# Layer 0: the loads of the sorted rows move from the sync engine's queue to the scalar engine's queue

A Trainium2 kernel in raw Bass, reviewed for correctness before it was run.

## The reference

~~~python
import numpy as np
import jax
import jax.numpy as jnp
def _softmax(x, axis=-1):
    return jax.nn.softmax(x, axis=axis)
def _gelu(x):
    return jax.nn.gelu(x, approximate=True)
def _silu(x):
    return jax.nn.silu(x)
def _sigmoid(x):
    return jax.nn.sigmoid(x)
def _layernorm(x, axis=-1, eps=1e-05):
    m = jnp.mean(x, axis=axis, keepdims=True)
    v = jnp.var(x, axis=axis, keepdims=True)
    return (x - m) / jnp.sqrt(v + eps)
def _scatter_add(tgt, idx, src, axis=0):
    return tgt.at[idx].add(src)
def _segment_sum(src, seg, n):
    return jax.ops.segment_sum(src, seg, n)
kernel_name = 'mk_gnn_resnorm_d2_gnn_r32_3bfae3'
def setup_inputs(seed: int=0):
    np.random.seed(seed)
    _w = jnp.asarray
    def _rec_inputs():
        import jax
        import jax.numpy as jnp
        _gk = jax.random.key(seed)
        x = -0.0003713 + 1 * jax.random.normal(jax.random.fold_in(_gk, 1), (3125, 128), jnp.float32)
        _s = jax.random.randint(jax.random.fold_in(_gk, 2), (25000,), 0, 3125, jnp.int32)
        _d = jax.random.randint(jax.random.fold_in(_gk, 3), (25000,), 0, 3125, jnp.int32)
        _loop = jnp.arange(3125, dtype=jnp.int32)
        src = jnp.concatenate([_s, _d, _loop])
        dst = jnp.concatenate([_d, _s, _loop])
        _o = jnp.argsort(dst, stable=True)
        src = src[_o]
        dst = dst[_o]
        edge_attr_128 = -5.16925e-05 + 1.00005 * jax.random.normal(jax.random.fold_in(_gk, 11), (53125, 128), jnp.float32)
        return (x, src, dst, edge_attr_128)
    x, src, dst, edge_attr_128 = _rec_inputs()
    def _L0_gnn_setup():
        import jax, jax.numpy as jnp
        import numpy as np
        N_NODES = 3125
        N_EDGES = 50000
        D = 128
        D_OUT = 128
        key = jax.random.key(seed)
        k1, k2, k3, k4 = jax.random.split(key, 4)
        x = jax.random.normal(k1, (N_NODES, D), dtype=jnp.float32)
        edge_index = jax.random.randint(k2, (2, N_EDGES), 0, N_NODES, dtype=jnp.int64)
        W = jax.random.normal(k3, (2 * D, D_OUT), dtype=jnp.float32) * 0.05
        b = jax.random.normal(k4, (D_OUT,), dtype=jnp.float32) * 0.05
        return {'x': x, 'edge_index': edge_index, 'W': W, 'b': b}
    _L0_gnn_all = _L0_gnn_setup()
    _L0_gnn_in = {k: v for k, v in _L0_gnn_all.items() if k in ('W', 'b')}
    del _L0_gnn_all
    def _L1_gnn_setup():
        import jax, jax.numpy as jnp
        import numpy as np
        N = 50000
        E = 25000
        D = 128
        H = 4
        C = 32
        NEG_SLOPE = 0.2
        key = jax.random.key(seed)
        ks = jax.random.split(key, 10)
        s = 1.0 / np.sqrt(D)
        return {'x': jax.random.normal(ks[0], (N, D), jnp.float32), 'edge_index': jax.random.randint(ks[1], (2, E), 0, N, dtype=jnp.int32), 'edge_attr': jax.random.normal(ks[2], (E, D), jnp.float32), 'W_l': jax.random.normal(ks[3], (D, H * C), jnp.float32) * s, 'b_l': jnp.zeros((H * C,), jnp.float32), 'W_r': jax.random.normal(ks[4], (D, H * C), jnp.float32) * s, 'b_r': jnp.zeros((H * C,), jnp.float32), 'W_e': jax.random.normal(ks[5], (D, H * C), jnp.float32) * s, 'att': jax.random.normal(ks[6], (H, C), jnp.float32) * (1.0 / np.sqrt(C)), 'bias': jnp.zeros((H * C,), jnp.float32)}
    _L1_gnn_all = _L1_gnn_setup()
    _L1_gnn_in = {k: v for k, v in _L1_gnn_all.items() if k in ('W_l', 'b_l', 'W_r', 'b_r', 'W_e', 'att', 'bias')}
    del _L1_gnn_all
    return {'x': x, 'src': src, 'dst': dst, 'edge_attr_128': edge_attr_128, 'L0_gnn_W': _L0_gnn_in['W'], 'L0_gnn_b': _L0_gnn_in['b'], 'L1_gnn_W_l': _L1_gnn_in['W_l'], 'L1_gnn_b_l': _L1_gnn_in['b_l'], 'L1_gnn_W_r': _L1_gnn_in['W_r'], 'L1_gnn_b_r': _L1_gnn_in['b_r'], 'L1_gnn_W_e': _L1_gnn_in['W_e'], 'L1_gnn_att': _L1_gnn_in['att'], 'L1_gnn_bias': _L1_gnn_in['bias']}
def reference(x, src, dst, edge_attr_128, L0_gnn_W, L0_gnn_b, L1_gnn_W_l, L1_gnn_b_l, L1_gnn_W_r, L1_gnn_b_r, L1_gnn_W_e, L1_gnn_att, L1_gnn_bias):
    import jax
    import jax.numpy as jnp
    def _L0_gnn_ref(x, edge_index, W, b):
        import jax, jax.numpy as jnp
        import numpy as np
        N_NODES = 3125
        N_EDGES = 50000
        D = 128
        D_OUT = 128
        row, col = (edge_index[0], edge_index[1])
        n = x.shape[0]
        agg = jax.ops.segment_sum(x[col], row, num_segments=n)
        deg = jax.ops.segment_sum(jnp.ones((row.shape[0],), dtype=x.dtype), row, num_segments=n)
        agg = agg / (deg[:, None] + 1e-06)
        h = jnp.concatenate([x, agg], axis=1)
        return jax.nn.relu(h @ W + b)
    def _L1_gnn_ref(x, edge_index, edge_attr, W_l, b_l, W_r, b_r, W_e, att, bias):
        import jax, jax.numpy as jnp
        import numpy as np
        N = 50000
        E = 25000
        D = 128
        H = 4
        C = 32
        NEG_SLOPE = 0.2
        n = x.shape[0]
        src, dst = (edge_index[0], edge_index[1])
        loop_sum = jax.ops.segment_sum(edge_attr, dst, num_segments=n)
        cnt = jax.ops.segment_sum(jnp.ones((src.shape[0],), x.dtype), dst, num_segments=n)
        loop_attr = loop_sum / jnp.maximum(cnt, 1.0)[:, None]
        loop_idx = jnp.arange(n, dtype=src.dtype)
        src_f = jnp.concatenate([src, loop_idx])
        dst_f = jnp.concatenate([dst, loop_idx])
        ea_f = jnp.concatenate([edge_attr, loop_attr], axis=0)
        x_l = (x @ W_l + b_l).reshape(n, H, C)
        x_r = (x @ W_r + b_r).reshape(n, H, C)
        e = (ea_f @ W_e).reshape(-1, H, C)
        s = jax.nn.leaky_relu(x_l[src_f] + x_r[dst_f] + e, negative_slope=NEG_SLOPE)
        alpha = jnp.einsum('ehc,hc->eh', s, att)
        amax = jax.ops.segment_max(alpha, dst_f, num_segments=n)
        ex = jnp.exp(alpha - amax[dst_f])
        denom = jax.ops.segment_sum(ex, dst_f, num_segments=n)
        alpha = ex / denom[dst_f]
        msg = x_l[src_f] * alpha[:, :, None]
        out = jax.ops.segment_sum(msg, dst_f, num_segments=n)
        return out.reshape(n, H * C) + bias
    edge_index = jnp.stack([src, dst])
    x = _layernorm(x + _L0_gnn_ref(x, edge_index, L0_gnn_W, L0_gnn_b), axis=-1)
    x = _layernorm(x + _L1_gnn_ref(x, edge_index, edge_attr_128, L1_gnn_W_l, L1_gnn_b_l, L1_gnn_W_r, L1_gnn_b_r, L1_gnn_W_e, L1_gnn_att, L1_gnn_bias), axis=-1)
    return x
_drawn_inputs = setup_inputs
def setup_inputs(seed=0):
    import zlib
    import numpy as np
    out = dict(_drawn_inputs(seed))
    spreads = {'L1_gnn_b_l': (0.0, 0.1), 'L1_gnn_b_r': (0.0, 0.77), 'L1_gnn_bias': (0.0, 0.1)}
    factors = {}
    for name, (base, spread) in spreads.items():
        noise = np.random.default_rng([zlib.crc32(name.encode()), seed]).standard_normal(out[name].shape)
        drawn = base * np.exp(spread * noise) if base else spread * noise
        out[name] = jnp.asarray(drawn.astype(out[name].dtype))
    for name, factor in factors.items():
        out[name] = (out[name] * factor).astype(out[name].dtype)
    return out
~~~

## The kernel before

This version passed the check below.

Parts that the change does not touch are left out, as marked.

~~~python
from contextlib import ExitStack
import concourse.bass as bass
from concourse import mybir
F32 = mybir.dt.float32
BF16 = mybir.dt.bfloat16
I32 = mybir.dt.int32
I16 = mybir.dt.int16
ALU = mybir.AluOpType
ACT = mybir.ActivationFunctionType
AX = mybir.AxisListType
P = 128
BANK = 512
U = 4
B = 6
B2 = 8
BIG = 2.0 ** 100
SLOPE = 0.2
LN_EPS = 1e-5
DEG_EPS = 1e-6
ROWW = 132
class Shapes:
    def __init__(self, n_nodes, n_edges, heads):
# ... lines 23 to 29 left out
        self.GS, self.NG = B * U, 19
        self.T2 = -(-self.CR * self.TE // P)
        self.K2 = self.T2 + self.NT - 1
        assert self.T * self.TE == n_edges and self.CR * self.CC == self.T
        assert self.K >= self.T + self.NT - 1 and self.K % (B * U) == 0
        assert self.GS * self.NG == self.K and self.GS * heads <= P
        assert self.K2 % U == 0 and self.CR % 5 == 0
def repeat(ap, dim, n):
    shape = list(ap.shape)
    shape.insert(dim, n)
    return ap.unsqueeze(dim).broadcast_to(shape)
class Steps:
    def __init__(self, sem):
        self.sem, self.n = sem, 0
    def inc(self, instruction):
        instruction.then_inc(self.sem, 1)
        self.n += 1
        return self.n
def numbers(nc, engine, table, first, count, top):
    _, values = nc.values_load_multi_w_load_instructions(
        table[0:1, bass.ds(first, count)], engines=[engine.engine], min_val=0, max_val=top,
        skip_runtime_bounds_check_because="prepare() bounds the tables' numbers")
    return values
def passes(engine, count, body):
# ... lines 54 to 56 left out
def wait_before(engine, sem, value):
    if not (isinstance(value, int) and value <= 0):
        engine.wait_ge(sem, value)
def numbers_before(nc, engine, table, i, count, top, lag):
    if isinstance(i, int):
        return [None] * lag + list(numbers(nc, engine, table, 0, count - lag, top))
    return numbers(nc, engine, table, i * count - lag, count, top)
def block_numbers_before(nc, engine, table, i, top):
    if isinstance(i, int):
        values = numbers(nc, engine, table, 0, (B - 1) * U, top)
        return [None] + [values[b * U:(b + 1) * U] for b in range(B - 1)]
    values = numbers(nc, engine, table, i * (B * U) - U, B * U, top)
    return [values[b * U:(b + 1) * U] for b in range(B)]
def clear_window(pe, m, ps, width):
# ... lines 71 to 76 left out
def slot_flags(dve, g, m, step):
    def link(ins):
        dve.wait_ge(step.sem, step.inc(ins))
    K, NG, GS, H = g.K, g.NG, g.GS, g.H
# ... lines 81 to 92 left out
    step.inc(dve.tensor_scalar(m.met[:], repeat(joined[:, :, 0], 2, H), 0.0, -1.0, ALU.is_equal, ALU.mult))
    step.inc(dve.tensor_scalar(m.begun[:], joined[:, :, 0], 0.0, None, ALU.is_equal))
    step.inc(dve.tensor_copy(m.whole_ends[:, 0, :], whole[:, :, 0]))
    step.inc(dve.tensor_copy(m.whole_ends[:, 1, :], whole[:, :, GS - 1]))
    link(dve.memset(m.first[0:1, :].rearrange("o (g s) -> o g s", g=NG)[:, :, 0], 1.0))
PHASES = ("buckets", "totals", "starts", "first pair", "pairs", "chunk 1", "chunk 2", "chunk 3", "chunk 4", "place", "window",
          "placed")
def layer0(nc, g, m, a):
    CR, CC, TE, K, NT, T = g.CR, g.CC, g.TE, g.K, g.NT, g.T
    NB = K // U
    K2, T2, NP = g.K2, g.T2, g.CC
    G2 = K2 // U
    CH = CR // 5
    AHEAD, RINGS = 4, 3
    OFF = 2.0 ** 17
    ready = [min(-(-(CR * (p + 1) + NT - 1) // U), NB) for p in range(NP)]
    when = []
    for p in range(NP - 1):
        when += [ready[p] + AHEAD + q * (CR // U) // G2 for q in range(G2)]
    tail = max(NB, when[-1] + 1)
    when += [tail + q for q in range(G2)]
    END = when[-1] + 2
    phase_at = {(CR // U * (p - 1) + 1 + k, name): p for p in range(1, NP) for k, name in enumerate(PHASES)}
    windows = [slice(CR * p, CR * (p + 1) if p < NP - 1 else K) for p in range(NP)]
    ROWS = NP * T2 * P
    def gathers(s):
        return [q for q, at in enumerate(when) if at == s]
    with ExitStack() as ctx:
        def sb(name, shape, dt=F32):
            return ctx.enter_context(nc.sbuf_tensor(name, shape, dt))
        def sem(name):
            return ctx.enter_context(nc.semaphore(name))
        def psum(name, shape):
            return ctx.enter_context(nc.psum_tensor(name, shape, F32))
# ... lines 127 to 158 left out
        begun_b = sb("begun_b", [NT, K2])
        iota_t2 = sb("iota_t2", [1, NP * K2])
        bucket_row = sb("bucket_row", [1, K2])
        place = sb("place", [TE, CR])
# ... lines 163 to 167 left out
        row = [sb(f"row{b}", [P, U, ROWW]) for b in range(B)]
        row_in = [sb(f"row_in{b}", [P, U, ROWW]) for b in range(B2)]
        onehot_s = [sb(f"onehot_s{b}", [P, U, P]) for b in range(RINGS)]
        away = sb("away_s", [P, U])
# ... lines 172 to 181 left out
        ps_g = psum("ps_g", [P, U, BANK // 2])
        loaded, weights_in, cleared = sem("loaded"), sem("weights_in"), sem("cleared")
        preset = sem("preset")
        dve_sem = sem("dve_step")
# ... lines 186 to 191 left out
        in_bucket_ready, total_found, total_copied, counts_found, start_ready, base_ready = (
            sem("in_bucket_ready"), sem("total_found"), sem("total_copied"), sem("counts_found"), sem("start_ready"),
            sem("base_ready"))
        first_found_p, begun_ready, pairs_found, pairs_ready = (
            sem("first_found_p"), sem("begun_ready"), sem("pairs_found"), sem("pairs_ready"))
        chunk_summed, chunk_placed, place_turned, place_copied, window_found, placed = (
            sem("chunk_summed"), sem("chunk_placed"), sem("place_turned"), sem("place_copied"), sem("window_found"),
            sem("placed"))
        attr_in = [sem(f"attr_in{b}") for b in range(B)]
        row_out = [sem(f"row_out{b}") for b in range(B)]
        row_back = [sem(f"row_back{b}") for b in range(B2)]
        apart_ready, onehot_ready, turned, turned_copied, spread_done, row_copied, meta_ready = (
            sem("apart_0_ready"), sem("onehot_ready"), sem("turned"), sem("turned_copied"), sem("spread_done"),
            sem("row_copied"), sem("meta_ready"))
        attr_summed, attr_added = sem("attr_summed"), sem("attr_added")
        away_found, onehot_s_ready, src_summed, src_added = (
            sem("away_found"), sem("onehot_s_ready"), sem("src_summed"), sem("src_added"))
        block = ctx.enter_context(nc.Block())
        step = Steps(dve_sem)
        MAIN = (NT - 1) * P
        COUNTED, ZEROED, PRESET = 8, 10, 13 + 2 * B
        FIRST_AT = 14
        CHUNK_BANKS = [ps_c, ps_x, ps_t, ps_g[:, 0:2, :].rearrange("p a w -> p (a w)"),
                       ps_a[:, 0:2, :].rearrange("p a w -> p (a w)")]
        steps = range(END)
        def scattered(engine, blocks):
            for b in range(B):
                n = len(range(b, blocks, B))
                if n:
                    engine.wait_ge(row_out[b], 16 * U * n)
        def sum_bank(q):
            return ps_a if q >= (NP - 1) * G2 and q % 2 else ps_g
        @block.sync
        def _(sp):
            sp.dma_start(src_i[:], a["src"].rearrange("(c r e) -> r c e", c=CC, r=CR)).then_inc(loaded, 16)
            sp.dma_start(dst_i[:], a["dst"].rearrange("(c r e) -> r c e", c=CC, r=CR)).then_inc(loaded, 16)
            ends = a["dst"].rearrange("(t e) -> t e", e=TE)[:, TE - 1:TE]
            sp.wait_ge(preset, 1)
            sp.dma_start(prev_i[1:CR, 0:1], ends[0:CR - 1], allow_slow_non_contiguous=True).then_inc(loaded, 16)
            for c in range(1, CC):
                sp.dma_start(prev_i[:, c:c + 1], ends[c * CR - 1:(c + 1) * CR - 1],
                             allow_slow_non_contiguous=True).then_inc(loaded, 16)
            sp.wait_ge(preset, ZEROED)
            for p in range(NP):
                sp.dma_start(m.sorted_rows[(p + 1) * T2 - 1], zero).then_inc(cleared, 16)
            for dst, src in (
                (m.x[:, 0:NT - 1, :], a["x"][0:MAIN].rearrange("(n p) d -> p n d", p=P)),
                (m.x[0:g.LAST, NT - 1, :], a["x"][MAIN:g.N]),
                (m.w0[:], a["W0"].rearrange("(c p) d -> p c d", p=P)),
                (m.w_lr[:, 0, :], a["W_l"]), (m.w_lr[:, 1, :], a["W_r"]), (m.w_e[:], a["W_e"]),
                (m.rows[0:1, 0, :], a["b0"].unsqueeze(0)), (m.rows[0:1, 1, :], a["b_l"].unsqueeze(0)),
                (m.rows[0:1, 2, :], a["b_r"].unsqueeze(0)),
                (m.rows[0:1, 3, :], a["att"].rearrange("h c -> (h c)").unsqueeze(0)),
                (m.rows[0:1, 4, :], a["bias"].unsqueeze(0)),
            ):
                sp.dma_start(dst, src).then_inc(weights_in, 16)
            def load_rows(q):
                if q % G2 == 0:
                    scattered(sp, ready[q // G2])
                    sp.wait_ge(cleared, 16 * NP)
                    sp.wait_ge(pairs_ready, q // G2 + 1)
                if q >= B2:
                    sp.wait_ge(src_summed, q - B2 + 1)
                tiles = numbers(nc, sp, m.tile2_i, q * U, U, NP * T2 - 1)
                for u in range(U):
                    sp.dma_start(row_in[q % B2][:, u, :], m.sorted_rows[bass.ds(tiles[u], 1), :, :].rearrange(
                        "o p w -> (o p) w")).then_inc(row_back[q % B2], 16)
            sp.wait_ge(numbers_ready, 1)
            begun = 0
            for j in range(END + 2):
                if j < NB:
                    if j >= B:
                        sp.wait_ge(attr_summed, j - B + 1)
                    tiles = numbers(nc, sp, m.tile_i, j * U, U, T - 1)
                    for u in range(U):
                        sp.dma_start(attr[j % B][:, u, 0:P], a["ea"][bass.ds(tiles[u] * TE, TE), :]).then_inc(
                            attr_in[j % B], 16)
                while begun < len(when) and when[begun] + 2 <= j:
                    load_rows(begun)
                    begun += 1
            sp.wait_ge(weights_in, 16 * 11)
        @block.gpsimd
        def _(pool):
            limit = pool.to_reg(ROWS - 1)
            iota = dict(allow_small_or_imprecise_dtypes=True)
            pool.memset(prev_i[:], -1).then_inc(preset, 1)
            pool.iota(m.column[:], [[1, P]], 0, 0, **iota).then_inc(preset, 1)
            pool.iota(m.row_no[:], [[0, 1]], 0, 1, **iota).then_inc(preset, 1)
            pool.iota(iota_k[:], [[1, K]], 0, 0, **iota).then_inc(preset, 1)
            pool.iota(tile_no[:], [[CR, CC]], 0, 1, **iota).then_inc(preset, 1)
            pool.memset(ones[:], 1.0).then_inc(preset, 1)
            pool.memset(ones_half[:], 1.0).then_inc(preset, 1)
            pool.iota(iota_t2[:], [[T2, NP], [1, K2]], 0, 0, **iota).then_inc(preset, 1)
            pool.memset(m.x[:, NT - 1, :], 0.0).then_inc(preset, 1)
            pool.memset(zero, 0.0).then_inc(preset, 1)
            pool.memset(m.ones_row[:], 1.0).then_inc(preset, 1)
            pool.memset(m.zeros[:], 0.0).then_inc(preset, 1)
            pool.memset(m.place_idx[:], ROWS).then_inc(preset, 1)
            for b in range(B):
                pool.memset(attr[b][:, :, P:P + 1], 1.0).then_inc(preset, 1)
                pool.memset(row[b][:], 1.0).then_inc(preset, 1)
            pool.memset(m.src_sum[:], 0.0).then_inc(src_added, 1)
            pool.memset(m.attr_sum[:], 0.0).then_inc(attr_added, 1)
            pool.wait_ge(cleared, 16 * NP)
            for j in range(NB):
                pool.wait_ge(placed, min((j * U + U - 1) // CR, NP - 1) + 1)
                pool.wait_ge(row_copied, j + 1)
                pool.wait_ge(meta_ready, j + 1)
                for u in range(U):
                    k = j * U + u
                    pool.indirect_dma_start(
                        out=m.sorted_rows.rearrange("k p w -> (k p) w"),
                        out_offset=bass.IndirectOffsetOnAxis(ap=m.place_idx[:, k:k + 1], axis=0),
                        in_=row[j % B][:, u, :], in_offset=None,
                        bounds_check=limit, oob_is_err=False).then_inc(row_out[j % B], 16)
            for b in range(B):
                pool.wait_ge(row_out[b], 16 * U * len(range(b, NB, B)))
        @block.scalar
        def _(act):
            def copy_totals(p):
                act.wait_ge(total_found, p + 1)
                if p:
                    act.wait_ge(counts_found, p)
                act.copy(total[:], ps_p[0:CR, 0:NT]).then_inc(total_copied, 1)
            def copy_places(p):
                act.wait_ge(place_turned, p + 1)
                if p >= 2:
                    act.wait_ge(window_found, p - 1)
                act.copy(place_t[:, p % 2, :], ps_p[0:CR, 256:256 + TE]).then_inc(place_copied, 1)
            def make_onehot(j):
                if j >= 1:
                    act.wait_ge(onehot_ready, j)
                for u in range(U):
                    act.activation(apart[:, u, :], m.column[0:TE, :], ACT.Abs, bias=m.dst_lo[0:TE, j * U + u:j * U + u + 1],
                                   scale=-1.0).then_inc(apart_ready, 1)
                act.wait_ge(apart_ready, (j + 1) * U)
                if j >= RINGS:
                    act.wait_ge(attr_summed, j - RINGS + 1)
                    act.wait_ge(turned, j - RINGS + 1)
                act.activation(onehot[j % RINGS][:], apart[:], ACT.Relu, bias=1.0, scale=-1.0).then_inc(onehot_ready, 1)
            def copy_turned(j):
                act.wait_ge(turned, j + 1)
                if j >= 2:
                    act.wait_ge(spread_done, j - 1)
                act.copy(onehot_t[j % 2][:], ps_t[:, 0:U * TE].rearrange("p (u e) -> p u e", u=U)).then_inc(
                    turned_copied, 1)
            act.wait_ge(preset, COUNTED)
            act.wait_ge(buckets_turned, 1)
            act.copy(bucket_t[:], ps_p[0:TE, 0:CC * CR]).then_inc(buckets_copied, 1)
            copy_totals(0)
            act.wait_ge(src_found, 1)
            act.copy(src_of, ps_g[0:TE, 2:4, :].rearrange("e a w -> e (a w)")[:, 0:K]).then_inc(src_copied, 1)
            act.wait_ge(dst_ready, 1)
            make_onehot(0)
            copy_places(0)
            make_onehot(1)
            copy_turned(0)
            act.wait_ge(preset, PRESET)
            for j in steps:
                if j + 1 < NB:
                    copy_turned(j + 1)
                if j + 2 < NB:
                    make_onehot(j + 2)
                if j < NB:
                    act.wait_ge(spread_done, j + 1)
                    if j >= B:
                        act.wait_ge(row_out[j % B], 16 * U * (j // B))
                    act.copy(row[j % B][0:TE, :, 0:P], ps_x[0:TE, :].rearrange("p (u d) -> p u d", u=U)).then_inc(
                        row_copied, 1)
                if (p := phase_at.get((j, "totals"))) is not None:
                    copy_totals(p)
                if (p := phase_at.get((j, "window"))) is not None:
                    copy_places(p)
                if j == FIRST_AT + 1:
                    act.wait_ge(first_found, 1)
                    act.copy(m.first[0:TE, :], ps_p[0:TE, 0:K]).then_inc(first_copied, 1)
                for which in range(2):
                    if j == FIRST_AT + 2 + which:
                        act.wait_ge(ends_found, which + 1)
                        act.copy(m.end_rows[:, which, :], ps_p[0:4, 0:K]).then_inc(ends_copied, 1)
        @block.vector
        def _(dve):
            def link(ins):
                dve.wait_ge(dve_sem, step.inc(ins))
            def find_buckets(p):
                dve.wait_ge(buckets_copied, 1)
                if p:
                    dve.wait_ge(chunk_summed, 5 * p)
                dve.tensor_tensor(in_bucket[:], repeat(bucket_t[:, p * CR:(p + 1) * CR], 2, NT),
                                  repeat(m.column[0:TE, 0:NT], 1, CR), ALU.is_equal).then_inc(in_bucket_ready, 1)
            def find_starts(p):
                dve.wait_ge(counts_found, p + 1)
                link(dve.tensor_tensor_scan(upto_b[:], ones[:, 0:NT], ps_p[0:CR, 64:64 + NT], 0.0, ALU.mult, ALU.add))
                if p:
                    dve.wait_ge(first_found_p, p)
                dve.scalar_tensor_tensor(start[:], ps_p[0:CR, 64:64 + NT], -1.0, upto_b[:], ALU.mult, ALU.add).then_inc(
                    start_ready, 1)
                dve.wait_ge(start_ready, p + 1)
                link(dve.scalar_tensor_tensor(base[:], start[:], float(p * T2 * P) - OFF, ps_p[0:CR, 32:32 + NT],
                                              ALU.add, ALU.add))
                dve.tensor_tensor(spread_base, repeat(base[:], 1, CR), repeat(m.ident[0:CR, 0:CR], 2, NT),
                                  ALU.mult).then_inc(base_ready, 1)
            def find_first_pairs(p):
                dve.wait_ge(first_found_p, p + 1)
                link(dve.tensor_copy(first_i[:], ps_p[0:NT, 96:97]))
                link(dve.tensor_scalar(first_i[:], first_i[:], 7, None, ALU.arith_shift_right))
                link(dve.scalar_tensor_tensor(first_p[:], first_i[:], 1.0, m.row_no[0:NT, :], ALU.mult, ALU.add))
                dve.tensor_scalar(begun_b[:], iota_k[0:NT, 0:K2], first_p[:, 0:1], None, ALU.is_ge).then_inc(begun_ready, 1)
            def find_pairs(p):
                cols = slice(p * K2, (p + 1) * K2)
                blocks = slice(p * G2, (p + 1) * G2)
                found = ps_p[:, 128:128 + K2]
                dve.wait_ge(pairs_found, p + 1)
                step.inc(dve.tensor_scalar(m.bucket2[:, cols], found, -1.0, float(P), ALU.add, ALU.mult))
                link(dve.tensor_scalar(bucket_row[:], found[0:1, :], -1.0, None, ALU.add))
                step.inc(dve.scalar_tensor_tensor(m.tile2_i[:, cols], bucket_row[:], -1.0, iota_t2[:, cols],
                                                  ALU.mult, ALU.add))
                each = bucket_row[:].rearrange("o (j u) -> o j u", u=U)
                step.inc(dve.tensor_copy(m.base2_i[:, blocks], each[:, :, 0]))
                link(dve.tensor_tensor(m.window2_i[:, cols].rearrange("o (j u) -> o j u", u=U), each,
                                       repeat(each[:, :, 0], 2, U), ALU.subtract))
                dve.sem_inc(pairs_ready, 1)
            def place_chunk(p, c, bank):
                dve.wait_ge(chunk_summed, 5 * p + c + 1)
                if p and c == 0:
                    dve.wait_ge(place_turned, p)
                dve.tensor_reduce(place[:, c * CH:(c + 1) * CH],
# ... lines 419 to 479 left out
            def add_attr(j, base_no):
                acc = m.attr_sum[:, bass.ds(base_no, U), :]
                dve.wait_ge(attr_summed, j + 1)
                dve.wait_ge(attr_added, j + 1)
                dve.tensor_tensor(acc, acc, ps_a[:, :, 0:P + 1], ALU.add).then_inc(attr_added, 1)
            def add_src(q, base_no):
                acc = m.src_sum[:, bass.ds(base_no, U), :]
                dve.wait_ge(src_summed, q + 1)
                dve.wait_ge(src_added, q + 1)
                dve.tensor_tensor(acc, acc, sum_bank(q)[:, :, 0:P + 1], ALU.add).then_inc(src_added, 1)
            def make_onehot_s(q):
                if q % G2 == 0:
                    dve.wait_ge(pairs_ready, q // G2 + 1)
                dve.wait_ge(row_back[q % B2], 16 * U * (q // B2 + 1))
                if q:
                    dve.wait_ge(onehot_s_ready, q)
                dve.tensor_tensor(away[:], row_in[q % B2][:, :, P + 1], m.bucket2[:, q * U:(q + 1) * U],
                                  ALU.subtract).then_inc(away_found, 1)
                dve.wait_ge(away_found, q + 1)
                if q >= RINGS:
                    dve.wait_ge(src_summed, q - RINGS + 1)
                dve.tensor_tensor(onehot_s[q % RINGS][:], repeat(m.column[:], 1, U), repeat(away[:], 2, P),
                                  ALU.is_equal).then_inc(onehot_s_ready, 1)
            bases, bases2 = {}, {}
            dve.wait_ge(numbers_ready, 1)
            for j in steps:
                if j < NB:
                    if j >= B:
                        dve.wait_ge(row_out[j % B], 16 * U * (j // B))
                    dve.tensor_copy(row[j % B][0:TE, :, P + 1], src_of[:, j * U:(j + 1) * U]).then_inc(meta_ready, 1)
                if 1 <= j <= NB:
                    if (j - 1) % B == 0:
                        found = numbers(nc, dve, m.base_i, j - 1, min(B, NB - j + 1), g.NT - 1)
                        bases = {j - 1 + k: v for k, v in enumerate(found)}
                    add_attr(j - 1, bases[j - 1])
                for q in gathers(j):
                    make_onehot_s(q)
                    if q:
                        if (q - 1) % 9 == 0:
                            found = numbers(nc, dve, m.base2_i, q - 1, 9, g.NT - 1)
                            bases2 = {q - 1 + k: v for k, v in enumerate(found)}
                        add_src(q - 1, bases2[q - 1])
# ... lines 522 to 540 left out
                if j == FIRST_AT + 4:
# ... lines 542 to 544 left out
                    slot_flags(dve, g, m, step)
            add_src(len(when) - 1, bases2[len(when) - 1])
        @block.tensor
        def _(pe):
# ... lines 549 to 568 left out
            def sum_chunk(p, c, bank):
                pe.wait_ge(base_ready, p + 1)
                tiles = slice(c * CH, (c + 1) * CH)
                pe.matmul(bank[0:TE, 0:CH * NT], rank[:], in_bucket[:, tiles, :].rearrange("e t b -> e (t b)"),
                          start=True, stop=False)
                pe.matmul(bank[0:TE, 0:CH * NT], ones[:, 0:TE], spread_base[:, tiles, :].rearrange("r t b -> r (t b)"),
                          start=False, stop=True).then_inc(chunk_summed, 1)
            def turn_places(p):
                pe.wait_ge(chunk_placed, 5 * (p + 1))
                pe.wait_ge(pairs_ready, p + 1)
                pe.transpose(ps_p[0:CR, 256:256 + TE], place[:], m.ident[0:TE, 0:TE]).then_inc(place_turned, 1)
            def pick_places(p):
# ... lines 581 to 620 left out
            def sum_src(q, places):
                bank = sum_bank(q)
                pe.wait_ge(src_added, q + 1 if q <= (NP - 1) * G2 else q)
                if bank is ps_a:
                    pe.wait_ge(attr_added, NB + 1)
                clear_window(pe, m, bank, P + 1)
                pe.wait_ge(onehot_s_ready, q + 1)
                for u in range(U):
                    mm = pe.matmul(bank[:, bass.ds(places[u], 1), 0:P + 1], onehot_s[q % RINGS][:, u, :],
                                   row_in[q % B2][:, u, 0:P + 1], start=False, stop=(u == U - 1), skip_group_check=True)
                mm.then_inc(src_summed, 1)
            pe.wait_ge(weights_in, 16 * 11)
            pe.wait_ge(preset, PRESET)
# ... lines 634 to 636 left out
            nodes_of, places_of, places2 = {}, {}, {}
            for j in steps:
                if j < NB and j % 3 == 0:
                    found = numbers(nc, pe, m.node_i, j * U, 3 * U, g.NT - 1)
                    nodes_of = {j + k: found[k * U:(k + 1) * U] for k in range(3)}
                    found = numbers(nc, pe, m.window_i, j * U, 3 * U, U - 1)
                    places_of = {j + k: found[k * U:(k + 1) * U] for k in range(3)}
                if j + 1 < NB:
                    turn(j + 1)
                if j < NB:
# ... lines 647 to 649 left out
                    for u in range(U):
                        mm = pe.matmul(ps_a[:, bass.ds(places_of[j][u], 1), 0:P + 1], onehot[j % RINGS][:, u, :],
                                       attr[j % B][:, u, :], start=False, stop=(u == U - 1), skip_group_check=True)
                    mm.then_inc(attr_summed, 1)
# ... lines 654 to 656 left out
                    for u in range(U):
                        mm = pe.matmul(ps_x[0:TE, u * P:(u + 1) * P], onehot_t[j % 2][:, u, :],
                                       m.x[:, bass.ds(nodes_of[j][u], 1), :], start=True, stop=True)
                    mm.then_inc(spread_done, 1)
                for q in gathers(j):
                    if q % 3 == 0:
                        pe.wait_ge(pairs_ready, q // G2 + 1)
                        found = numbers(nc, pe, m.window2_i, q * U, 3 * U, U - 1)
                        places2 = {q + k: found[k * U:(k + 1) * U] for k in range(3)}
                    sum_src(q, places2[q])
# ... lines 667 to 683 left out
                if j == FIRST_AT:
                    pe.wait_ge(more_ready, 1)
                    pe.wait_ge(place_copied, 2)
                    pe.wait_ge(pairs_ready, 2)
                    by_slot(ps_p, TE, first_f).then_inc(first_found, 1)
                for which in range(2):
# ... lines 690 to 695 left out
def center(vec, done, y, stats):
    D = y.shape[2]
# ... lines 698 to 707 left out
def normalize(vec, done, y, stats):
    D = y.shape[2]
# ... lines 710 to 713 left out
def nodes(nc, g, m):
    NT, D = g.NT, P
    CH, LAG = 5, 2
    NCH = NT // CH
    PLACES = 2 * NT
    SQUARE_AT, ROOT_AT = CH + 3, 2 * CH + 3
    assert NCH * CH == NT
    with ExitStack() as ctx:
        def sb(name, shape, dt=F32):
            return ctx.enter_context(nc.sbuf_tensor(name, shape, dt))
        def sem(name):
            return ctx.enter_context(nc.semaphore(name))
# ... lines 726 to 729 left out
        ps_t = [ctx.enter_context(nc.psum_tensor(f"ps_node_t{b}", [P, BANK], F32)) for b in range(3)]
        ps = [ctx.enter_context(nc.psum_tensor(f"ps_node{b}", [P, BANK], F32)) for b in range(3)]
        ps_att = ctx.enter_context(nc.psum_tensor("ps_att", [P, BANK], F32))
        ps_spare = ctx.enter_context(nc.psum_tensor("ps_spare", [P, BANK], F32))
# ... lines 734 to 783 left out
        def _(act):
# ... lines 785 to 790 left out
            for k in range(PLACES):
# ... lines 792 to 796 left out
                c = (k - SQUARE_AT) // CH
                if (k - SQUARE_AT) % CH == 0 and 0 <= c < NCH:
                    act.wait_ge(steps_sem, centered[c])
                    act.activation(square[:, chunk(c), :], m.x1[:, chunk(c), :], ACT.Square).then_inc(squared, 1)
                c = (k - ROOT_AT) // CH
                if (k - ROOT_AT) % CH == 0 and 0 <= c < NCH:
                    act.wait_ge(steps_sem, variance[c])
                    act.activation(stats[:, 2, chunk(c)], stats[:, 1, chunk(c)], ACT.Sqrt).then_inc(sqrt_done, 1)
# ... lines 805 to 851 left out
def attend(nc, g, m, a):
    TE, H, K, GS, NG = g.TE, g.H, g.K, g.GS, g.NG
    NB = K // U
    R = GS * H
    RING, LAG = 2 * B, 9
    W = P + 2 * H
    STATIC = 3 * B
    LOOPS = (NB - STATIC) // RING
    assert STATIC + LOOPS * RING == NB and K == NG * GS
    with ExitStack() as ctx:
        def sb(name, shape, dt=F32):
            return ctx.enter_context(nc.sbuf_tensor(name, shape, dt))
        def sem(name):
            return ctx.enter_context(nc.semaphore(name))
# ... lines 866 to 892 left out
        ps_e = ctx.enter_context(nc.psum_tensor("ps_ce", [P, BANK], F32))
        ps_t = ctx.enter_context(nc.psum_tensor("ps_ct", [P, BANK], F32))
        ps_s = [ctx.enter_context(nc.psum_tensor(f"ps_cs{b}", [P, BANK], F32)) for b in range(2)]
        ps_m = ctx.enter_context(nc.psum_tensor("ps_m", [P, U, BANK // 2], F32))
        ps_r = ctx.enter_context(nc.psum_tensor("ps_rows", [P, BANK], F32))
        ps_b = ctx.enter_context(nc.psum_tensor("ps_back", [P, BANK], F32))
# ... lines 899 to 901 left out
        xl_in = [sem(f"xl_in{b}") for b in range(RING)]
        index_ready, index_preset, begun = sem("index_c_ready"), sem("index_c_preset"), sem("begun_c")
        apart_ready = sem("apart_ready")
        away_ready = sem("away_ready")
# ... lines 906 to 922 left out
        block = ctx.enter_context(nc.Block())
        def steps(engine, one_step, static=STATIC):
            for j in range(static):
                one_step(0, j)
# ... lines 927 to 932 left out
        def _(sp):
            def one_step(i, off):
                if off >= NB:
                    return
                j, b = i * RING + off, off % B
                tiles = numbers(nc, sp, m.tile_i, j * U, U, g.T - 1)
                if off >= B:
                    sp.wait_ge(attr_turned, j - B + 1)
                for u in range(U):
                    sp.dma_start(attr[b][:, u, :], a["ea"][bass.ds(tiles[u] * TE, TE), :]).then_inc(attr_in[b], 16)
            steps(sp, one_step)
        @block.gpsimd
        def _(pool):
# ... lines 946 to 948 left out
            def one_step(i, off):
# ... lines 950 to 952 left out
                if b == 0:
                    if off >= RING:
                        for k in range(B):
                            pool.wait_ge(xl_in[x + k], (i + off // RING) * (16 * U))
                    pool.tensor_copy(index[half][0:TE, :], m.src_idx[:, bass.ds(j * U, GS)]).then_inc(index_ready, 1)
                    pool.wait_ge(index_ready, i * 2 + off // B + 1)
                if off >= RING:
                    pool.wait_ge(message_ready, j - RING + 1)
                pool.sem_inc(begun, 1)
                for u in range(U):
                    pool.indirect_dma_start(
                        out=xl[x][:, u, :], out_offset=None, in_=m.xl_rows,
                        in_offset=bass.IndirectOffsetOnAxis(
                            ap=index[half][:, b * U + u:b * U + u + 1], axis=0)).then_inc(xl_in[x], 16)
            steps(pool, one_step)
            pool.tensor_tensor(m.x1[:], m.x1[:], repeat(m.bias[:], 1, g.NT), ALU.add)
        @block.scalar
        def _(act):
            def make_onehot(j, off):
                if off >= 1:
                    act.wait_ge(onehot_ready, j)
                for u in range(U):
                    act.activation(apart[:, u, :], m.column[0:TE, :], ACT.Abs, bias=m.dst_lo[0:TE, bass.ds(j * U + u, 1)],
                                   scale=-1.0).then_inc(apart_ready, 1)
                act.wait_ge(apart_ready, (j + 1) * U)
# ... lines 978 to 988 left out
            def one_step(i, off):
# ... lines 990 to 1006 left out
                if b == 1 and middle:
# ... lines 1008 to 1015 left out
                    if off > 2 * B:
                        act.wait_ge(carry_ready, grp - 1)
                    act.copy(way[:], repeat(m.way[:, :, bass.ds(grp - 1, 1), :].rearrange("o d g s -> o d (g s)"), 2, H)).then_inc(
                        way_ready, 1)
                if b == 2 and middle:
# ... lines 1021 to 1039 left out
        def _(dve):
            LINKS = 18
# ... lines 1042 to 1057 left out
            def find_carries(n, grp, at):
# ... lines 1059 to 1068 left out
                dve.tensor_tensor(seam_row[:], m.column[0:1, :], m.dst_lo[0:1, bass.ds(at * GS, 1)].broadcast_to([1, P]),
                                  ALU.is_equal).then_inc(chain, 1)
                dve.tensor_copy(change8[:, H:2 * H], m.met[:, bass.ds(at, 1), :].rearrange("o g h -> o (g h)")).then_inc(
                    chain, 1)
                dve.wait_ge(chain, n + 8)
# ... lines 1074 to 1088 left out
                dve.wait_ge(chain, n + 13)
                dve.tensor_scalar(change[:], change[:], m.begun[:, bass.ds(at, 1)], None, ALU.mult).then_inc(change_ready, 1)
                dve.scalar_tensor_tensor(held[:], carry[:, 0, :, GS - 1], m.whole_ends[:, 1, bass.ds(at, 1)],
                                         last_row[:, :, GS - 1], ALU.add, ALU.max).then_inc(chain, 1)
# ... lines 1093 to 1261 left out
def finish(nc, g, m, out):
    NT, H, D = g.NT, g.H, P
    CH = 5
    NCH = NT // CH
    with ExitStack() as ctx:
        def sb(name, shape, dt=F32):
            return ctx.enter_context(nc.sbuf_tensor(name, shape, dt))
        def sem(name):
            return ctx.enter_context(nc.semaphore(name))
# ... lines 1271 to 1347 left out
def program(nc, a, out):
    g = Shapes(a["x"].shape[0], a["src"].shape[0], a["att"].shape[0])
    m = Tables()
    with ExitStack() as ctx:
        def sb(name, shape, dt=F32):
            return ctx.enter_context(nc.sbuf_tensor(name, shape, dt))
        D = a["x"].shape[1]
# ... lines 1355 to 1384 left out
        m.sorted_rows = nc.dram_tensor("sorted_rows", (g.CC * g.T2, P, ROWW), F32, kind="Internal").ap()
# ... lines 1386 to 1390 left out
        m.xl_rows = nc.dram_tensor("xl_rows", (P * g.NT, D), F32, kind="Internal").ap()
# ... lines 1392 to 1397 left out
_NAMES = {
# ... lines 1399 to 1402 left out
def kernel(**inputs):
# ... lines 1404 to 1409 left out
    for name, short in _NAMES.items():
        array = _np.ascontiguousarray(inputs[name])
        arrays[f"in_{short}"] = array
        aps[short] = nc.dram_tensor(f"in_{short}", array.shape, _mybir.dt.from_np(array.dtype),
                                    kind="ExternalInput").ap()
    out = nc.dram_tensor("out_0", inputs["x"].shape, _mybir.dt.float32, kind="ExternalOutput").ap()
# ... lines 1416 to 1419 left out
~~~

## The change

The sorted rows that layer 0 reads back from DRAM are now fetched by DMAs issued on the scalar engine. The sync queue is left with the edge-attribute loads alone, so neither stream holds up the other. `load_rows` keeps its waits, its ring of `B2` buffers and its `when[begun] + 2 <= j` schedule. The scalar loop is lengthened to `END + 2` trips so that every load is still issued.

~~~diff
--- before.py
+++ after.py
@@ -244,32 +244,17 @@
                 (m.rows[0:1, 3, :], a["att"].rearrange("h c -> (h c)").unsqueeze(0)),
                 (m.rows[0:1, 4, :], a["bias"].unsqueeze(0)),
             ):
                 sp.dma_start(dst, src).then_inc(weights_in, 16)
-            def load_rows(q):
-                if q % G2 == 0:
-                    scattered(sp, ready[q // G2])
-                    sp.wait_ge(cleared, 16 * NP)
-                    sp.wait_ge(pairs_ready, q // G2 + 1)
-                if q >= B2:
-                    sp.wait_ge(src_summed, q - B2 + 1)
-                tiles = numbers(nc, sp, m.tile2_i, q * U, U, NP * T2 - 1)
-                for u in range(U):
-                    sp.dma_start(row_in[q % B2][:, u, :], m.sorted_rows[bass.ds(tiles[u], 1), :, :].rearrange(
-                        "o p w -> (o p) w")).then_inc(row_back[q % B2], 16)
             sp.wait_ge(numbers_ready, 1)
-            begun = 0
             for j in range(END + 2):
                 if j < NB:
                     if j >= B:
                         sp.wait_ge(attr_summed, j - B + 1)
                     tiles = numbers(nc, sp, m.tile_i, j * U, U, T - 1)
                     for u in range(U):
                         sp.dma_start(attr[j % B][:, u, 0:P], a["ea"][bass.ds(tiles[u] * TE, TE), :]).then_inc(
                             attr_in[j % B], 16)
-                while begun < len(when) and when[begun] + 2 <= j:
-                    load_rows(begun)
-                    begun += 1
             sp.wait_ge(weights_in, 16 * 11)
         @block.gpsimd
         def _(pool):
             limit = pool.to_reg(ROWS - 1)
@@ -346,9 +331,21 @@
             copy_places(0)
             make_onehot(1)
             copy_turned(0)
             act.wait_ge(preset, PRESET)
-            for j in steps:
+            def load_rows(q):
+                if q % G2 == 0:
+                    scattered(act, ready[q // G2])
+                    act.wait_ge(cleared, 16 * NP)
+                    act.wait_ge(pairs_ready, q // G2 + 1)
+                if q >= B2:
+                    act.wait_ge(src_summed, q - B2 + 1)
+                tiles = numbers(nc, act, m.tile2_i, q * U, U, NP * T2 - 1)
+                for u in range(U):
+                    act.dma_start(row_in[q % B2][:, u, :], m.sorted_rows[bass.ds(tiles[u], 1), :, :].rearrange(
+                        "o p w -> (o p) w")).then_inc(row_back[q % B2], 16)
+            begun = 0
+            for j in range(END + 2):
                 if j + 1 < NB:
                     copy_turned(j + 1)
                 if j + 2 < NB:
                     make_onehot(j + 2)
@@ -357,8 +354,11 @@
                     if j >= B:
                         act.wait_ge(row_out[j % B], 16 * U * (j // B))
                     act.copy(row[j % B][0:TE, :, 0:P], ps_x[0:TE, :].rearrange("p (u d) -> p u d", u=U)).then_inc(
                         row_copied, 1)
+                while begun < len(when) and when[begun] + 2 <= j:
+                    load_rows(begun)
+                    begun += 1
                 if (p := phase_at.get((j, "totals"))) is not None:
                     copy_totals(p)
                 if (p := phase_at.get((j, "window"))) is not None:
                     copy_places(p)
~~~

## The check

The check is the build for the chip, then a run in the instruction-level simulator with its race detector on. The run must end, and the outputs must be finite and agree with the reference within bounds. The ways it can end:

A. it passes
B. a data race: two accesses to the same memory (SBUF, PSUM or DRAM) that nothing orders, a PSUM bank conflict among them
C. a semaphore race: a wait that different increments can meet, or an increment or clear that is not ordered with a wait and can change what the wait sees
D. deadlock or hang: instructions wait on each other for ever, whether the build finds the cycle, the simulator stops, or the run times out
E. NaN or inf turns up in an output or on the way
F. wrong values: finite, but they differ from the reference by more than the check allows
G. a read of memory that was never written or still holds another tile's data, or an access out of bounds
H. the build refuses the kernel: no space, an operand or instruction that the hardware rules do not allow, or a check of the builder such as low-precision accumulation
I. the chip stops the program with an error

## The review, before the run

**Sizes.** `K = 24 * 19 = 456`, `U = 4` and `NB = 114`. `T * TE = 53125` and the asserts leave `TE = 125`, `T = 425`, `CR = 85`, `CC = NP = 5`. Hence `T2 = 84`, `K2 = 108`, `G2 = 27`. `ready[0] = ceil(109 / 4) = 28`, so `when` starts 32, 32, 33 and ends at 142, and `END = 144`.

**Progress of the scalar queue (least trusted).** The schedule condition was written for the sync engine. There, step `j` is gated only by `sp.wait_ge(attr_summed, j - B + 1)`, so the sync engine runs up to six blocks ahead of the tensor engine. With `j = when[q] + 2` the gate is `attr_summed >= when[q] - 3`, so the load is issued before anyone needs it.

The scalar engine has no such lead. Each of its steps opens with `copy_turned(j + 1)`, which does `act.wait_ge(turned, j + 2)`. The tensor engine runs `turn(j + 1)` in its own step `j`. The scalar engine therefore cannot get past the head of step `j` until the tensor engine has entered step `j`.

Trace for `q = 0`, `when[0] = 32`:
- The tensor engine at step 32 runs `turn(33)`, so `turned` is 34. It then reaches `gathers(32) = [0, 1]`, and `sum_src(0)` waits on `pe.wait_ge(onehot_s_ready, 1)`.
- The vector engine at step 32 runs `make_onehot_s(0)`, which waits on `row_back[0] >= 64` before it can raise `onehot_s_ready`.
- `row_back[0]` is now raised only by `load_rows(0)` in scalar step 34, the first `j` with `32 + 2 <= j`.
- The scalar engine finishes step 32, since `turned >= 34` holds. At step 33 it runs `copy_turned(34)` and waits for `turned >= 35`. That increment comes from `turn(34)` in tensor step 33, behind the blocked `sum_src(0)`.

The cycle is scalar, tensor, vector, then the DMA the scalar engine has not issued. Nothing outside it raises any of the three semaphores. The other queues drain and stop: the sync engine runs out of `attr_summed`, and gpsimd runs out of `row_copied`. It would not arise for loads whose step is past `NB`, because `copy_turned` and the `spread_done` wait are skipped there, but the first load is at 34 against 114.

A safe version would issue the load at or before scalar step `when[q]`, for example `when[begun] - 2 <= j`. At scalar step 30, `scattered` needs blocks 0 to 27, whose `row_copied` increments precede it. For ring reuse, `sum_src(q - 8)` then lies about six tensor steps before `when[q]`.

**Counts.** `row_back[b]` still receives `16 * U` per load, against `16 * U * (q // B2 + 1)`. All 135 loads would be issued by `j = 144` in a loop of 146 trips. The counts are right; only the issue position is wrong.

**Reuse of `row_in`.** `act.wait_ge(src_summed, q - B2 + 1)` guards each overwrite, and `sum_src` follows `onehot_s_ready`, so both readers are done. No race.

**DRAM ordering.** `scattered(act, ...)` waits for the full `row_out` counts, and `cleared` covers the zeroed tiles. Reads follow writes.

**Number table.** `m.tile2_i` is written by the vector engine and published by `dve.sem_inc(pairs_ready, 1)` after a `link` wait that covers it. The scalar engine waits on `pairs_ready` before its register loads, so having no `numbers_ready` wait of its own is harmless here.

**Legality.** Per the Trainium skill's "DMA: Bandwidth & Descriptors", plain copies issued from SP or ACT are both hardware-generated. The register offset into DRAM has the form the sync queue used. No shape, dtype or arithmetic changes, and no PSUM access is added.

**Extra trips.** For `j >= END` the block work is guarded by `j < NB`, the phase dictionary or `FIRST_AT`. Safe.

Chances: A 2%, B 1%, C 1%, D 94%, E 0%, F 0%, G 1%, H 1%, I 0%.

Forecast: D.

## The result

The version deadlocked.

~~~text
DeadlockException: Deadlock detected!
simulate(): machine quiescent with 7 timeline(s) still parked — deadlock:
  core 0 I-11702: parked on SemWait { wait: SyncWait { sync_type: semaphore, id: 148, ant_name: Some("row_back0"), wait_mode: sem_ge_imm, wait_value: Some(64), wait_reg: None }, receive_overhead_ns: 7 }
  core 0 I-11704: parked on DeviceAcquire { device: Engine { engine: DVE, component: WAIT_STAGE }, role: OTHER, parts: DeviceParts { mask: 65535, mode: 0 } }
  core 0 I-11706: parked on DeviceAcquire { device: Engine { engine: DVE, component: WAIT_STAGE }, role: OTHER, parts: DeviceParts { mask: 65535, mode: 0 } }
  core 0 I-1559: parked on SemWait { wait: SyncWait { sync_type: semaphore, id: 163, ant_name: Some("attr_summed"), wait_mode: sem_ge_imm, wait_value: Some(34), wait_reg: None }, receive_overhead_ns: 0 }
  core 0 I-40444: parked on SemWait { wait: SyncWait { sync_type: semaphore, id: 166, ant_name: Some("onehot_s_ready"), wait_mode: sem_ge_imm, wait_value: Some(1), wait_reg: None }, receive_overhead_ns: 12 }
  core 0 I-4670: parked on SemWait { wait: SyncWait { sync_type: semaphore, id: 161, ant_name: Some("row_copied"), wait_mode: sem_ge_imm, wait_value: Some(34), wait_reg: None }, receive_overhead_ns: 8 }
  core 0 I-5773: parked on SemWait { wait: SyncWait { sync_type: semaphore, id: 158, ant_name: Some("turned"), wait_mode: sem_ge_imm, wait_value: Some(35), wait_reg: None }, receive_overhead_ns: 4 }
  Core 0: PE waits for DVE, DVE waits for ACT, ACT waits for PE.
  The program has branches, so an instruction said to be still to come may never run.
  Core 0: PE is stuck at I-40444 (FusedRegOps, just before kernel.py:629): onehot_s_ready (Sem166) is 0 and must be >= 1. DVE I-11704 (TensorTensor, kernel.py:501) would add 1, but comes 1 instruction after I-11702, where DVE is stuck; 134 more instructions would add to it.
  Core 0: DVE is stuck at I-11702 (TensorTensor, kernel.py:496): row_back0 (Sem148) is 0 and must be >= 64. ACT I-5823 (DMACopy, kernel.py:344) would add 16, but comes 26 instructions after I-5773, where ACT is stuck; 67 more instructions would add to it.
  Core 0: ACT is stuck at I-5773 (EventSemaphore, just before kernel.py:321): turned (Sem158) is 34 and must be >= 35. PE I-18344 (Matmult, kernel.py:619) would add 1, but comes 26 instructions after I-40444, where PE is stuck; 79 more instructions would add to it.
[cut]
~~~

## The repair

A later version passed the same check. Against the failing version:

~~~diff
--- before.py
+++ after.py
@@ -349,19 +349,19 @@
                     copy_turned(j + 1)
                 if j + 2 < NB:
                     make_onehot(j + 2)
                 if j < NB:
                     act.wait_ge(spread_done, j + 1)
                     if j >= B:
                         act.wait_ge(row_out[j % B], 16 * U * (j // B))
                     act.copy(row[j % B][0:TE, :, 0:P], ps_x[0:TE, :].rearrange("p (u d) -> p u d", u=U)).then_inc(
                         row_copied, 1)
-                while begun < len(when) and when[begun] + 2 <= j:
+                while begun < len(when) and when[begun] - 1 <= j:
                     load_rows(begun)
                     begun += 1
                 if (p := phase_at.get((j, "totals"))) is not None:
                     copy_totals(p)
                 if (p := phase_at.get((j, "window"))) is not None:
                     copy_places(p)
                 if j == FIRST_AT + 1:
                     act.wait_ge(first_found, 1)
                     act.copy(m.first[0:TE, :], ps_p[0:TE, 0:K]).then_inc(first_copied, 1)
~~~

## Why

**The fault.** The scalar engine now runs `while begun < len(when) and when[begun] + 2 <= j:` inside the loop that also calls `copy_turned(j + 1)`. The two steps of delay came from the sync queue and are too late for the scalar queue.

With `ready[0] = 28` and `AHEAD = 4`, `when[0] = 32`, so `load_rows(0)` is issued in scalar step 34. Order within each queue:

- **Scalar.** `copy_turned(34)` is called at the head of step 33. `load_rows(0)` comes later, in step 34.
- **Tensor.** Step 32 calls `turn(33)` and sums block 32, then reaches `sum_src(0)` through `gathers(32)`. `turn(34)` comes later, in step 33.
- **Vector.** In step 32, `make_onehot_s(0)` waits, after its wait on `pairs_ready`, for `row_back[0]` to reach `16 * U * 1 = 64`. Its increment of `onehot_s_ready` comes later in the same call.

Each queue is therefore stopped ahead of the instruction that another needs:

- The scalar engine waits for `turned` >= 35, which only `turn(34)` can supply.
- The tensor engine waits in `sum_src(0)` for `onehot_s_ready` >= 1.
- The vector engine waits for `row_back0` >= 64, which only `load_rows(0)` can supply.

The tool reports this cycle: "PE waits for DVE, DVE waits for ACT, ACT waits for PE." Its remaining counts agree:

- `turned` lacks turns 34 to 113, which is 80 increments: the one named and "79 more".
- `onehot_s_ready` lacks all 135 loads: one and "134 more".
- `row_back0` lacks 17 loads of 4 DMAs, which is 68: one and "67 more".

Two more parked waits follow from the cycle and do not cause it. The wait for `attr_summed` >= 34 is the sync loop's `j - B + 1` at `j = 39`. The wait for `row_copied` >= 34 is gpsimd's `j + 1` at `j = 33`.

**Why the earlier version passed.** On the sync queue, step 34 was gated by `sp.wait_ge(attr_summed, j - B + 1)`, that is 29. The tensor engine reaches 29 in step 28, before `sum_src(0)`. The sync queue's six buffers of lead absorbed the `+ 2`. The scalar queue has no such lead, because while `j < NB` its step `j` needs the tensor engine's step `j`.

**The repair.** One line changes, to `when[begun] - 1 <= j`. Loads 0 and 1 are then issued in scalar step 31. That point needs `turned` >= 33 and `spread_done` >= 32, both raised in tensor step 31, before `sum_src(0)`.

The ring wait `src_summed >= q - B2 + 1` is met by `sum_src(q - 8)`, which by the arithmetic of `when` lies at least six tensor steps before `when[q]`. `scattered` at load 0 needs blocks 0 to 27, which the scalar engine copied in earlier steps.

This is a cure: it removes the load's dependence on work behind the blocked `sum_src`, no wait is weakened, and the later version passed the same check.

The move of the loads to the scalar queue stays and was not wrong in itself. The longer `range(END + 2)` plays no part in the deadlock. With the repair the last load falls in step 141, so the extra trips do nothing.

**Not settled.** By the code, issuing at `when[begun] <= j` would also break the cycle, since `turn(when[q] + 1)` and the spread of that step precede the gathers. That form and the review's `- 2` are not run. Nothing shown says whether the move makes the kernel faster.

## On a chip

Yes: the three queues would stop in the same way, and the run would end in an execution timeout. This rests on the order of waits in the code and on the Trainium skill's "Debugging Trainium Hangs", which lists an unsatisfiable set of semaphore waits among the usual causes; no chip run is shown.

## The review in hindsight

The review was right in both letter and cause. The deciding step was to ask what gates each step of the queue that received the loads: "The scalar engine therefore cannot get past the head of step `j` until the tensor engine has entered step `j`." From there it traced `q = 0` through the scalar, tensor and vector queues. It arrived at `turned` >= 35 with the value at 34, `row_back[0]` >= 64 and the first `onehot_s_ready`, the three waits the tool printed.

It also predicted that the sync engine would stop on `attr_summed` and gpsimd on `row_copied`, and both appear among the parked waits. Its statement that a safe version issues the load "at or before scalar step `when[q]`" covers the repair, which uses `- 1` where the review's example used `- 2`.

## What to carry to other kernels

When a DMA moves from one engine's queue to another, recompute its issue point against the waits that already stand in the new queue. A schedule offset that was safe behind a loosely gated queue can fall behind a wait that the DMA's own consumer must release. For the first such transfer, write down for each queue which instruction it is stopped at and which instruction the others need from it, in code order. Correct increment counts do not rule out this fault: here every total matched and only the position was wrong.
